# A change to a kernel

A Trainium2 kernel in raw Bass. Each change is traced through the code before it is run; then its result is given, and at the end why.

## The inputs

From the reference program:

~~~python
kernel_name = 'mk_adj_resnorm_d4_adj_r2_a3e782'
~~~

The reference program's inputs, by name, type and shape:

~~~text
x: float32 [64, 128, 128]
adj: float32 [128, 128]
L0_gnn_W1: float32 [256, 128]
L0_gnn_b1: float32 [256]
L0_gnn_g1: float32 [256]
L0_gnn_be1: float32 [256]
L0_gnn_W2: float32 [128, 256]
L0_gnn_b2: float32 [128]
L0_gnn_g2: float32 [128]
L0_gnn_be2: float32 [128]
L1_gnn_W1: float32 [128, 128]
L1_gnn_b1: float32 [128]
L1_gnn_W2: float32 [128, 128]
L1_gnn_b2: float32 [128]
L2_gnn_W_lin: float32 [128, 128]
L2_gnn_W_val: float32 [128, 128]
L2_gnn_a: float32 [4, 32]
L2_gnn_W_out: float32 [128, 128]
L2_gnn_src: int32 [256]
L2_gnn_dst: int32 [256]
L3_gnn_Wg0: float32 [128, 128]
L3_gnn_bg0: float32 [128]
L3_gnn_Wg1: float32 [128, 128]
L3_gnn_bg1: float32 [128]
L3_gnn_Wih: float32 [4, 512, 128]
L3_gnn_Whh: float32 [4, 512, 128]
L3_gnn_bih: float32 [4, 512]
L3_gnn_bhh: float32 [4, 512]
~~~

## The kernel

This version passes the check below. Parts that the changes do not touch are left out, as marked.

~~~python
from contextlib import ExitStack
import numpy as np
import concourse.bass as bass
from concourse import mybir
from concourse.alu_op_type import AluOpType as ALU
FP = mybir.dt.float32
ACT = mybir.ActivationFunctionType
AX = mybir.AxisListType
B, N, D = 64, 128, 128
HID = 256
E = 256
HEADS = 4
DH = D // HEADS
SKIPS = 4
TPG = 4
GW = TPG * D
G = B // TPG
NC0 = HID // 128
EPS = 1e-5
SLOPE = 0.2
COLS = ["b1a", "b1b", "g1a", "g1b", "be1a", "be1b", "b2", "g2", "be2", "l1b1", "l1b2", "bg0", "bg1", "att"]
COL = {name: k for k, name in enumerate(COLS)}
BIH = len(COLS)
BHH = BIH + 4 * SKIPS
NCOL = BHH + 4 * SKIPS
MATS = ["w1a", "w1b", "w2a", "w2b", "l1w1", "l1w2", "wlin", "wval", "wout", "wg0", "wg1"]
MAT = {name: k * 128 for k, name in enumerate(MATS)}
PROBES = 15
PASSES = 3
MID = N // 2
ROUNDS = 2
LEVELS = 7
NUDGE = 1e-10
WY_GAP0 = range(0, 4)
WY_C = {0: 4, 3: 5, 6: 6, 9: 7, 12: 8}
WY_GAP1 = range(9, 12)
WY_D = {0: 12, 3: 13, 6: 14, 9: 15}
assert N == 2 ** LEVELS
CUT = 16
DEFLATE = 2.0 * np.sqrt(2.0) / (8.0 * 2.0 ** -24)
TINY = 1e-30
FAR = 1e30
SMALL, HUGE = 1e-15, 1e15
COUNTED = B // TPG
RUN = 8
RUNS = N // RUN
SETS = [slice(0, B // 2), slice(B // 2, B * 3 // 4), slice(B * 3 // 4, B)]
FIRST, REST = slice(0, B * 3 // 4), slice(B * 3 // 4, B)
L1, L2A, L2B, L3A = 0, G, 2 * G, 3 * G
END = 4 * G + 5
HALF = G // 2
UNIT_B = {1: 4, 2: 8, 3: 8, 4: 8}
BLOCK = 2 * UNIT_B[4] // TPG
UNIT_PAIRS = B // UNIT_B[4] // 2
GATE_FN = [ACT.Sigmoid, ACT.Sigmoid, ACT.Tanh, ACT.Sigmoid]
def build(nc, x, adj, adj_t, cols, mats, wih, whh, edges, out):
    ctx = ExitStack()
    with ctx:
        def sb(name, *shape, dt=FP):
            return ctx.enter_context(nc.sbuf_tensor(name, [N, *shape], dt))
        def sem(name):
            return ctx.enter_context(nc.semaphore(name))
        bank = [ctx.enter_context(nc.psum_tensor(f"bank{k}", [128, 512], FP)) for k in range(8)]
        X = sb("X", B * D)
        H = sb("H", NC0 * B * N)
        V2 = H[:, 0:B * D]
        HT = H[:, B * D:2 * B * D]
        OT = sb("OT", B * N)
# ... lines 69 to 76 left out
        ident = identw[:, 1:N + 1]
# ... lines 78 to 82 left out
        edge_idx = sb("edge_idx", E)
        head_mask = sb("head_mask", HEADS)
        sm = sb("sm", 64)
        AhT = sb("AhT", N)
        RT = sb("RT", 2, N + 1)
        A, unit_cols, XC = RT[:, 0, 0:N], RT[:, 1, 0:N], RT[:, 1, N:N + 1]
        QT = sb("QT", N)
        VB = sb("VB", N)
        VR = [sb(f"VR{h}", N) for h in range(2)]
# ... lines 92 to 95 left out
        WB = sb("WB", N)
# ... lines 97 to 106 left out
        hot = sb("hot", N)
        zup = sb("zup", N)
        Z = sb("Z", N)
        gam = sb("gam", N)
        sg = sb("sg", 96)
        ZT = sb("ZT", N)
        U = sb("U", N)
        UT = sb("UT", N)
        buf = [[sb(f"buf{k}{h}", GW) for h in range(2)] for k in range(3)]
        feed = [sb(f"feed{h}", GW) for h in range(2)]
        wide = [sb(f"wide{h}", 2 * GW) for h in range(2)]
# ... lines 118 to 122 left out
        XY = [buf[1][h][:, 0:2 * N] for h in range(2)]
# ... lines 124 to 144 left out
        both = sb("both", E)
        srcT = sb("srcT", 2, N)
        log_adj = sb("log_adj", E)
        same_f = sb("same_f", E)
        same_b = sb("same_b", E)
        far_f = sb("far_f", E)
        far_b = sb("far_b", E)
        a_blk = sb("a_blk", HEADS)
        le, pr, scf, scb = [OT[:, k * 2 * E:(k + 1) * 2 * E].rearrange("p (c e) -> p c e", c=2) for k in range(4)]
        attn = OT[:, 10 * E:12 * E].rearrange("p (c e) -> p c e", c=2)
        qs = [OT[:, 12 * E + h * GW:12 * E + (h + 1) * GW] for h in range(2)]
        wide2 = [OT[:, 16 * E + h * 2 * GW:16 * E + (h + 1) * 2 * GW] for h in range(2)]
        apad = edge_idx
        bsum = sb("bsum", 4 * SKIPS)
        xs = {w: [[V2[:, (w - 3) * 2048 + (h * w + i) * UNIT_B[w] * (N // w):][:, 0:UNIT_B[w] * (N // w)]
                   for i in range(w)] for h in range(2)] for w in (3, 4)}
        half = sb("half", 2 * UNIT_B[4])
        gate = [OT[:, h * 4 * GW:(h + 1) * 4 * GW].rearrange("p (g c) -> p g c", g=4) for h in range(2)]
        cell = [OT[:, (8 + h) * GW:(9 + h) * GW] for h in range(2)]
# ... lines 164 to 167 left out
        s_mat, s_w, s_edge, s_bis = sem("matrices_in"), sem("lstm_in"), sem("edges_in"), sem("bisected")
# ... lines 169 to 179 left out
        s_ed, s_edp, s_ln = sem("edges_ready"), sem("edges_product"), sem("log_done")
        def stage_sems(prefix, names):
            return {n: sem(f"{prefix}_{n}") for n in names.split()}
        a0 = stage_sems("l0a", "agg agg_copied hid hid_copied centre squared summed step scaled")
        c0 = stage_sems("l0c", "relu mm copied centre squared summed scaled")
        d0 = stage_sems("l0d", "affine tr added")
        f1 = stage_sems("l1", "w_sum w_centred turned turned_copied lin lin_copied ready u normed hid hid_relu val val_copied res added")
        g2 = stage_sems("l2a", "normed tr tr_copied proj q_copied v_copied gath gath_copied lrelu logit")
        x2 = stage_sems("softmax", "padded read exp_in exp attn turned copied")
        h2 = stage_sems("l2b", "vals weighted agg agg_copied res added")
        k3 = stage_sems("l3a", "normed agg agg_copied lin lin_biased lin_relu agg2 agg2_copied lin2 lin2_biased lin2_relu")
        m3 = stage_sems("lstm", "gates ig f gates_read cell tanh_cell h prod xs")
        o3 = stage_sems("out", "tr added stats scaled rstd rstd_step normed_pool normed_act normed_dve")
        wy = stage_sems("wy", "scaled product copied masked")
        block = ctx.enter_context(nc.Block())
        def tile(t, g, k):
            return t[:, bass.ds(g * GW + k * D, D)]
        def group(t, g):
            return t[:, bass.ds(g * GW, GW)]
        def m(name):
            return mat[:, MAT[name]:MAT[name] + 128]
        def c(name):
            return col[:, COL[name]:COL[name] + 1]
        def sc(j):
            return sm[:, j:j + 1]
# ... lines 205 to 207 left out
        def cw(j):
            return colw[:, j:j + 1]
# ... lines 210 to 215 left out
        def win(w, b0, i):
            n = N // w
            return HT.rearrange("p (b t) -> p b t", t=N)[:, bass.ds(b0, UNIT_B[w]), i:i + (n - 1) * w + 1:w]
        def gate_bank(w, h, j):
            if w < SKIPS:
                return bank[4 * (1 - h) + j][:, :]
            return bank[4 + 2 * h + j // 2][:, j % 2 * 256:(j % 2 + 1) * 256]
        def gates_of(i):
            return (0, 2, 3) if i == 0 else (0, 2, 1, 3)
        def out_gate(w, pair, h):
            return gate[h][:, 1 if w == 1 and pair % 2 else 3, :]
        def tanh_of(w, pair, h):
            return hprev[h] if w == 1 and pair % 2 else tcel[h]
        def lin_bank(g):
            return (6, 7, 1, 2, 3, 4, 5)[g % 7]
        def vals_bank(g):
            return 6 if g >= TPG and g % 2 else 2
        def unit(w, pair, i, h):
            return next(f for x, _, _, f in LSTM if x == w) + pair * 2 * w + 2 * i + h
        def copies(w, pair, i, h):
            return (0 if w == 3 else 24) + pair * 2 * w + 2 * i + h
        def cut(t, w):
            n = UNIT_B[w] * (N // w)
            return t[:, 0:n].rearrange("p (b v) -> p b v", b=UNIT_B[w])
        @block.sync
        def _(sp):
            sp.dma_start(adj_sb[:, :], adj).then_inc(s_adj, 16)
            sp.dma_start(adjT_sb[:, :], adj_t).then_inc(s_adj, 16)
            sp.dma_start(col[:, :], cols).then_inc(s_mat, 16)
            sp.dma_start(edge_i[:, :], edges).then_inc(s_edge, 16)
            sp.dma_start(mat[:, :], mats).then_inc(s_mat, 16)
            for k in range(4):
                b0, b1 = k * B // 4, (k + 1) * B // 4
                sp.dma_start(X[:, b0 * D:b1 * D].rearrange("p (b d) -> p b d", d=D),
                             x[b0:b1].rearrange("b n d -> n b d")).then_inc(s_x, 16)
            sp.wait_ge(s_bis, 1)
            sp.dma_start(wih_sb[:, :, :], wih).then_inc(s_w, 16)
            sp.dma_start(whh_sb[:, :, :], whh).then_inc(s_w, 16)
            def store(g):
                sp.dma_start(out[bass.ds(g * TPG, TPG)].rearrange("b n d -> n b d"),
                             group(X, g).rearrange("p (b d) -> p b d", d=D)).then_inc(s_store, 16)
# ... lines 257 to 272 left out
        def _(pool):
# ... lines 274 to 341 left out
            def l0_link(ins):
                l0_steps[0] += 1
                ins.then_inc(a0["step"], 1)
                pool.wait_ge(a0["step"], l0_steps[0])
            def batch_scale(k, width, gamma, beta):
                s1, s2, centre, dev = [tot[:, 2 * j:2 * j + width] for j in range(4)]
                scale, off_ = bnp[:, k:k + width], bnp[:, k + width:k + 2 * width]
                t0, t1 = bnp[:, 8:8 + width], bnp[:, 10:10 + width]
                l0_link(gp.tensor_scalar(s1, s1, 1.0 / (B * N), None, ALU.mult))
                l0_link(gp.tensor_tensor(dev, s1, centre, ALU.add))
                l0_link(gp.tensor_tensor(dev, dev, dev, ALU.mult))
                l0_link(gp.tensor_scalar(s2, s2, 1.0 / (B * N), EPS, ALU.mult, ALU.add))
                l0_link(gp.tensor_tensor(s2, s2, dev, ALU.subtract))
                l0_link(gp.tensor_tensor(t0, s2, half[:, 0:width], ALU.pow))
                l0_link(gp.tensor_tensor(t1, t0, t0, ALU.mult))
                l0_link(gp.tensor_tensor(t1, t1, s2, ALU.mult))
                l0_link(gp.tensor_scalar(t1, t1, -0.5, 1.5, ALU.mult, ALU.add))
                l0_link(gp.tensor_tensor(t0, t0, t1, ALU.mult))
                l0_link(gp.tensor_tensor(scale, gamma, t0, ALU.mult))
                l0_link(gp.tensor_tensor(t1, s1, scale, ALU.mult))
                return gp.tensor_tensor(off_, beta, t1, ALU.subtract)
            pool.wait_ge(s_mat, 2 * 16)
            pool.wait_ge(a0["summed"], 4)
            batch_scale(0, 2, col[:, COL["g1a"]:COL["g1a"] + 2], col[:, COL["be1a"]:COL["be1a"] + 2]
                        ).then_inc(a0["scaled"], 1)
            pool.wait_ge(c0["summed"], 2)
            batch_scale(4, 1, c("g2"), c("be2")).then_inc(c0["scaled"], 1)
            pool.wait_ge(s_bis, 1)
            gp.memset(apad[:, :], 0.0).then_inc(x2["padded"], 1)
            pool.wait_ge(x2["padded"], 1)
            gp.tensor_copy(apad[:, 124:128], a_blk[:, :]).then_inc(x2["padded"], 1)
            done_steps = [0]
            def link(ins):
                done_steps[0] += 1
                ins.then_inc(o3["rstd_step"], 1)
                pool.wait_ge(o3["rstd_step"], done_steps[0])
            def normalise(b):
                gp.tensor_scalar(X[:, b * D:(b + 1) * D], X[:, b * D:(b + 1) * D], mean[:, b:b + 1], rstd[:, b:b + 1],
                                 ALU.subtract, ALU.mult).then_inc(o3["normed_pool"], 1)
            for p in range(UNIT_PAIRS - 1):
                nb = 2 * UNIT_B[4]
                Q = slice(p * nb, (p + 1) * nb)
                me, mo, qe, qo = stx[:, Q, 1], stx[:, Q, 4], stx[:, Q, 2], stx[:, Q, 5]
                pool.wait_ge(o3["stats"], (p + 1) * BLOCK)
                gp.tensor_tensor(lnt[:, 0, Q], me, mo, ALU.subtract).then_inc(o3["rstd_step"], 1)
                gp.tensor_tensor(mean[:, Q], me, mo, ALU.add).then_inc(o3["rstd_step"], 1)
                done_steps[0] += 2
                link(gp.tensor_tensor(lnt[:, 1, Q], qe, qo, ALU.add))
                gp.tensor_tensor(lnt[:, 0, Q], lnt[:, 0, Q], lnt[:, 0, Q], ALU.mult).then_inc(o3["rstd_step"], 1)
                gp.tensor_scalar(mean[:, Q], mean[:, Q], 0.5, None, ALU.mult).then_inc(o3["rstd_step"], 1)
                done_steps[0] += 2
                link(gp.tensor_scalar(lnt[:, 1, Q], lnt[:, 1, Q], 1.0 / D, EPS, ALU.mult, ALU.add))
# ... lines 394 to 405 left out
        CONSTS = 21
        @block.vector
        def _(dve):
# ... lines 409 to 411 left out
            def did(ins):
                n[0] += 1
                ins.then_inc(s_vec, 1)
                return n[0]
            def link(ins):
                dve.wait_ge(s_vec, did(ins))
            def from_pe():
                pes[0] += 1
                dve.wait_ge(s_pe, pes[0])
            def from_sqrt():
                sqs[0] += 1
                dve.wait_ge(s_sqr, sqs[0])
            def from_act():
                acts[0] += 1
                dve.wait_ge(s_act, acts[0])
            def absolute(o, i):
                return v.scalar_tensor_tensor(out=o, in0=i, scalar=-1.0, in1=i, op0=ALU.mult, op1=ALU.max)
            def dot(o, a, b, tmp):
                return v.scalar_tensor_tensor(out=tmp, in0=a, scalar=1.0, in1=b, op0=ALU.mult, op1=ALU.mult,
                                              accum_out=o)
            def axpy(o, a, s, b):
                return v.scalar_tensor_tensor(out=o, in0=a, scalar=s, in1=b, op0=ALU.mult, op1=ALU.add)
# ... lines 434 to 466 left out
            def need(count):
                dve.wait_ge(s_vec, count)
            def finish_norm(Q=slice(0, B)):
                me, mo, qe, qo = stx[:, Q, 1], stx[:, Q, 4], stx[:, Q, 2], stx[:, Q, 5]
                did(v.tensor_tensor(lnt[:, 0, Q], me, mo, ALU.subtract))
                did(v.tensor_tensor(mean[:, Q], me, mo, ALU.add))
                link(v.tensor_tensor(lnt[:, 1, Q], qe, qo, ALU.add))
                did(v.tensor_tensor(lnt[:, 0, Q], lnt[:, 0, Q], lnt[:, 0, Q], ALU.mult))
                did(v.tensor_scalar(mean[:, Q], mean[:, Q], 0.5, None, ALU.mult))
                link(v.tensor_scalar(lnt[:, 1, Q], lnt[:, 1, Q], 1.0 / D, EPS, ALU.mult, ALU.add))
                axpy(lnt[:, 2, Q], lnt[:, 0, Q], 0.25, lnt[:, 1, Q]).then_inc(s_acta, 1)
            def finish_root(Q=slice(0, B)):
                from_act()
                link(v.reciprocal(rstd[:, Q], lnt[:, 3, Q]))
            def normalise(g, signal):
                for k in range(TPG):
                    b = g * TPG + k
                    ins = v.tensor_scalar(tile(X, g, k), tile(X, g, k), mean[:, bass.ds(b, 1)],
                                          rstd[:, bass.ds(b, 1)], ALU.subtract, ALU.mult)
                ins.then_inc(signal, 1)
            seen = [0]
            def row_stats(k=1):
                for b in range(seen[0], min(seen[0] + k, B)):
                    if b % TPG == 0:
                        dve.wait_ge(d0["added"], b // TPG + 1)
                    did(v.bn_stats(stx[:, b, :], X[:, b * D:(b + 1) * D]))
                seen[0] = min(seen[0] + k, B)
            def input_root(Q):
                from_act()
                v.reciprocal(rstd[:, Q], lnt[:, 3, Q]).then_inc(f1["ready"], 1)
            def edges(k):
                if k == 42:
                    dve.wait_ge(f1["w_sum"], 1)
                    axpy(m("l1w1"), bank[5][:, 0:D], -1.0 / D, m("l1w1")).then_inc(f1["w_centred"], 1)
                if k == 2:
                    dve.wait_ge(s_mat, 2 * 16)
                    did(v.tensor_tensor(bsum[:, :], col[:, BIH:BHH], col[:, BHH:NCOL], ALU.add))
                if k == 3:
                    did(v.tensor_scalar(a_blk[:, :], head_mask[:, :], c("att"), None, ALU.mult))
                if k == 4:
                    dve.wait_ge(s_edge, 16)
                    did(v.tensor_copy(ef[:, 0:4], edge_i[:, :]))
                if k == 5:
                    need(n[0])
                    did(v.tensor_scalar(ef[:, 4:5], ef[:, 0:1], float(E), part_idx[:, 0:1], ALU.mult, ALU.add))
                if k == 6:
                    did(v.tensor_scalar(ef[:, 5:6], ef[:, 1:2], float(E), part_idx[:, 0:1], ALU.mult, ALU.add))
                if k == 7:
                    need(n[0])
                    v.tensor_scalar(ef[:, 5:6], ef[:, 5:6], 128.0, None, ALU.add).then_inc(s_ed, 1)
                if k == 11:
                    dve.wait_ge(s_edp, 1)
                    did(v.tensor_copy(key_row, bank[3][:, 0:E]))
                if k == 12:
                    did(v.tensor_copy(b2b[:, :], bank[4][:, 0:D]))
                if k == 13:
                    did(v.tensor_scalar(B0[:, :], bank[4][:, D:2 * D], sc(RS), None, ALU.mult))
                if k == 14:
                    did(v.tensor_scalar(B1T[:, :], bank[4][:, 2 * D:3 * D], c("bg1"), None, ALU.mult))
                if k in (15, 16):
# ... lines 527 to 530 left out
                if k == 17:
                    need(n[0])
                    v.tensor_scalar(perm[:, 0, :], edge_idx[:, :], ef[:, 6:7], None, ALU.is_equal).then_inc(s_ed, 1)
                if k == 18:
                    v.tensor_scalar(perm[:, 1, :], edge_idx[:, :], ef[:, 7:8], None, ALU.is_equal).then_inc(s_ed, 1)
                if k == 23:
                    dve.wait_ge(s_edp, 2)
# ... lines 538 to 567 left out
            for k in range(N - 2):
                J = slice(k + 1, N)
# ... lines 570 to 690 left out
                def chain(ins):
                    count = did(ins)
                    if rnd == ROUNDS - 1:
                        row_stats()
                    need(count)
# ... lines 696 to 711 left out
                def lanes(t, j):
                    return t.rearrange("p d (m j) -> p (d m) j", j=RUN)[:, :, j]
                def both_parts(t):
                    return t.unsqueeze(1).to_broadcast([N, 2, 2 * RUNS])
# ... lines 716 to 871 left out
            def add_and_stats(g, src, ready, signal):
                dve.wait_ge(ready, g + 1)
                v.tensor_tensor(group(X, g), src, group(X, g), ALU.add).then_inc(signal, 1)
                dve.wait_ge(signal, g + 1)
                for k in range(TPG):
                    did(v.bn_stats(stx[:, g * TPG + k, :], tile(X, g, k)))
            def with_row(dst, src, row):
                return v.tensor_tensor(dst.rearrange("p (b d) -> p b d", d=D), src.rearrange("p (b d) -> p b d", d=D),
                                       row[:, :].unsqueeze(1).to_broadcast([N, TPG, D]), ALU.add)
            def norm_sets(t, first):
                for k, at_ in enumerate((HALF, G * 3 // 4, G)):
                    if t == first + at_:
                        need(n[0])
                        finish_norm(SETS[k])
                    if t == first + at_ + 1:
                        finish_root(SETS[k])
            def softmax(part, k):
                if part == 0:
                    dve.wait_ge(s_ln, 1)
                    dve.wait_ge(g2["logit"], (k + 1) * HALF)
                    v.tensor_tensor(le[:, k, :], bank[1][:, 0:E], log_adj[:, :], ALU.add).then_inc(x2["read"], 1)
                    dve.wait_ge(x2["read"], k + 1)
                    did(v.tensor_tensor_scan(scf[:, k, :], far_f[:, :], le[:, k, :], -FAR, ALU.add, ALU.max))
                    link(v.tensor_tensor_scan(scb[:, k, ::-1], far_b[:, ::-1], le[:, k, ::-1], -FAR, ALU.add, ALU.max))
                    link(v.tensor_tensor(scf[:, k, :], scf[:, k, :], scb[:, k, :], ALU.max))
                    v.tensor_tensor(le[:, k, :], le[:, k, :], scf[:, k, :], ALU.subtract).then_inc(x2["exp_in"], 1)
                if part == 1:
                    dve.wait_ge(x2["exp"], k + 1)
                    did(v.tensor_tensor_scan(scf[:, k, :], same_f[:, :], pr[:, k, :], 0.0, ALU.mult, ALU.add))
                    link(v.tensor_tensor_scan(scb[:, k, ::-1], same_b[:, ::-1], pr[:, k, ::-1], 0.0, ALU.mult, ALU.add))
                    link(v.tensor_tensor(scf[:, k, :], scf[:, k, :], scb[:, k, :], ALU.add))
                    did(v.tensor_tensor(scf[:, k, :], scf[:, k, :], pr[:, k, :], ALU.subtract))
                if part == 2:
                    need(n[0])
                    link(v.reciprocal(scb[:, k, :], scf[:, k, :]))
                    v.tensor_tensor(pr[:, k, :], pr[:, k, :], scb[:, k, :], ALU.mult).then_inc(x2["attn"], 1)
                if part == 3:
                    dve.wait_ge(x2["turned"], k + 1)
                    v.tensor_copy(attn[:, :, k * N:(k + 1) * N],
                                  bank[2 if k == 0 else 0][:, 0:E].rearrange("p (c n) -> p c n", c=2)
                                  ).then_inc(x2["copied"], 1)
            for t in range(END):
                norm_sets(t, L1 + 4)
                if t - L1 - 3 in range(G):
                    g = t - L1 - 3
                    dve.wait_ge(f1["val"], g + 1)
                    if g >= 2:
                        dve.wait_ge(f1["res"], g - 1)
                    with_row(buf[2][g % 2][:, :], bank[2][:, :], b2b).then_inc(f1["val_copied"], 1)
                if t - L1 - 4 in range(G):
                    dve.wait_ge(f1["normed"], t - L1 - 3)
                    add_and_stats(t - L1 - 4, bank[3][:, :], f1["res"], f1["added"])
                if t - L2A in range(G):
                    normalise(t - L2A, g2["normed"])
                if t - L2A - 2 in range(G):
                    g = t - L2A - 2
                    dve.wait_ge(g2["proj"], g + 1)
                    if g >= 2:
                        dve.wait_ge(g2["gath"], g - 1)
                    v.tensor_copy(qs[g % 2], bank[5][:, :]).then_inc(g2["q_copied"], 1)
                if t - L2A - 3 in range(G):
                    g = t - L2A - 3
                    dve.wait_ge(g2["gath_copied"], g + 1)
                    v.scalar_tensor_tensor(out=wide[g % 2][:, :], in0=wide[g % 2][:, :], scalar=SLOPE,
                                           in1=wide[g % 2][:, :], op0=ALU.mult, op1=ALU.max).then_inc(g2["lrelu"], 1)
                for k in range(2):
                    softmax(t - (L2A + 4 + HALF * (k + 1)), k)
                norm_sets(t, L2B + 2)
                if t - L2B in range(G):
                    g = t - L2B
                    dve.wait_ge(h2["vals"], g + 1)
                    if g >= 2:
                        dve.wait_ge(h2["agg"], g - 1)
                    if g % HALF == 0:
                        dve.wait_ge(x2["copied"], g // HALF + 1)
                    for k in range(2):
                        ins = v.tensor_tensor(
# ... lines 949 to 968 left out
            def copy_window(w, pair, i, h):
                if w == 3:
                    dve.wait_ge(m3["h"], unit(2, pair, 1, 1) + 1)
                else:
                    dve.wait_ge(m3["h"], unit(3, pair, 2, 1) + 1)
                v.tensor_copy(cut(xs[w][h][i], w), win(w, (pair * 2 + h) * UNIT_B[w], i)).then_inc(m3["xs"], 1)
# ... lines 975 to 987 left out
            def hidden(w, pair, i, h):
                dve.wait_ge(m3["tanh_cell"], unit(w, pair, i, h) + 1)
                dst = cut(hprev[h], w) if i < w - 1 else win(w, (pair * 2 + h) * UNIT_B[w], w - 1)
                v.tensor_tensor(dst, cut(out_gate(w, pair, h), w), cut(tanh_of(w, pair, h), w), ALU.mult).then_inc(m3["h"], 1)
            def residual(g):
                w = slice(g * GW, (g + 1) * GW)
                dve.wait_ge(o3["tr"], g + 1)
                v.tensor_tensor(X[:, w], bank[g % BLOCK][:, :], X[:, w], ALU.add).then_inc(o3["added"], 1)
                dve.wait_ge(o3["added"], g + 1)
            def stats(g, ks):
                for k in ks:
                    b = g * TPG + k
                    ins = v.bn_stats(stx[:, b, :], X[:, b * D:(b + 1) * D])
                if ks[-1] == TPG - 1:
                    ins.then_inc(o3["stats"], 1)
# ... lines 1003 to 1056 left out
        def _(act):
            a = nc.scalar
            asked = [0]
            def ask():
                asked[0] += 1
                act.wait_ge(s_acta, asked[0])
            act.wait_ge(s_sq, 1)
            a.activation(sm[:, SQ:SQ + 2], sm[:, DC:DC + 2], ACT.Sqrt).then_inc(s_sqr, 1)
            def norm_sqrt(Q=slice(0, B)):
                ask()
                a.activation(lnt[:, 3, Q], lnt[:, 2, Q], ACT.Sqrt).then_inc(s_act, 1)
# ... lines 1068 to 1078 left out
            def wy_start():
                act.wait_ge(wy["product"], 1)
                a.activation(NTn, bank[3][:, 0:N], ACT.Copy).then_inc(wy["copied"], 1)
                a.activation(buf[2][1][:, 0:2 * N], bank[3][:, N:3 * N], ACT.Copy)
                a.activation(XY[0][:, 0:N], ident, ACT.Copy)
                a.activation(XY[0][:, N:2 * N], ident, ACT.Copy).then_inc(wy["copied"], 1)
            def wy_keep(h):
                j = h // 2
                act.wait_ge(wy["product"], h + 2)
                if h == 2 * LEVELS:
                    a.activation(G1, bank[3][:, 0:N], ACT.Copy).then_inc(wy["copied"], 1)
                elif h == 2 * LEVELS + 1:
                    a.activation(QT[:, :], bank[4][:, 0:N], ACT.Copy).then_inc(wy["copied"], 1)
                elif h % 2 == 0:
                    a.activation(P1n, bank[3][:, 0:N], ACT.Copy).then_inc(wy["copied"], 1)
                else:
                    a.activation(XY[(j + 1) % 2], bank[4][:, 0:2 * N], ACT.Copy).then_inc(wy["copied"], 1)
            def hid(g, j):
                return H[:, g * GW + j * B * N:g * GW + j * B * N + GW]
# ... lines 1098 to 1174 left out
            def scaled_rows(g):
                act.wait_ge(f1["lin"], g + 1)
                for k in range(TPG):
                    b = g * TPG + k
                    ins = a.activation(tile(HT, g, k), bank[lin_bank(g)][:, k * D:(k + 1) * D], ACT.Copy,
                                       scale=rstd[:, b:b + 1])
                ins.then_inc(f1["lin_copied"], 1)
# ... lines 1182 to 1191 left out
            def norm_sets(t, first):
                for k, at_ in enumerate((HALF, G * 3 // 4, G)):
                    if t == first + at_:
                        norm_sqrt(SETS[k])
            for t in range(END):
                if t - L1 - 2 in range(G):
                    g = t - L1 - 2
                    act.wait_ge(f1["hid"], g + 1)
                    if g >= 2:
                        act.wait_ge(f1["val"], g - 1)
                    a.activation(buf[1][g % 2][:, :], bank[1][:, :], ACT.Relu, bias=c("l1b1")).then_inc(f1["hid_relu"], 1)
                    act.wait_ge(f1["ready"], 3)
                    for k in range(TPG):
                        b = g * TPG + k
                        ins = a.activation(tile(X, g, k), tile(X, g, k), ACT.Identity, scale=rstd[:, b:b + 1],
                                           bias=shift[:, b:b + 1])
                    ins.then_inc(f1["normed"], 1)
                norm_sets(t, L1 + 4)
                if t - L2A - 1 in range(G):
                    g = t - L2A - 1
                    act.wait_ge(g2["tr"], g + 1)
                    if g >= 2:
                        act.wait_ge(g2["proj"], g - 1)
                    a.activation(feed[g % 2][:, :], bank[4][:, :], ACT.Copy).then_inc(g2["tr_copied"], 1)
                if t - L2A - 2 in range(G):
                    g = t - L2A - 2
                    act.wait_ge(g2["proj"], g + 1)
                    a.activation(group(V2, g), bank[6][:, :], ACT.Copy).then_inc(g2["v_copied"], 1)
                if t - L2A - 3 in range(G):
                    g = t - L2A - 3
                    act.wait_ge(g2["gath"], g + 1)
                    if g >= 2:
                        act.wait_ge(g2["logit"], g - 1)
                    for k, half_bank in enumerate((bank[7], bank[0])):
                        ins = a.activation(wide[g % 2][:, k * GW:(k + 1) * GW], half_bank[:, :], ACT.Copy)
                    ins.then_inc(g2["gath_copied"], 1)
                for k in range(2):
                    if t == L2A + 4 + HALF * (k + 1):
                        act.wait_ge(x2["exp_in"], k + 1)
                        a.activation(pr[:, k, :], le[:, k, :], ACT.Exp).then_inc(x2["exp"], 1)
                if t - L2B - 1 in range(G):
                    g = t - L2B - 1
                    act.wait_ge(h2["agg"], g + 1)
                    if g >= 2:
                        act.wait_ge(h2["res"], g - 1)
                    a.activation(buf[0][g % 2][:, :], bank[4][:, :], ACT.Copy).then_inc(h2["agg_copied"], 1)
                norm_sets(t, L2B + 2)
                if t - L3A - 1 in range(G):
                    g = t - L3A - 1
                    act.wait_ge(k3["agg"], g + 1)
                    if g >= 2:
                        act.wait_ge(k3["lin"], g - 1)
                    a.activation(buf[1][g % 2][:, :], bank[0][:, :], ACT.Copy).then_inc(k3["agg_copied"], 1)
                if t - L3A - 2 in range(G):
                    g = t - L3A - 2
# ... lines 1247 to 1277 left out
            def tanh_cell(w, pair, i, h):
                act.wait_ge(m3["cell"], unit(w, pair, i, h) + 1)
                a.activation(cut(tanh_of(w, pair, h), w), cut(cell[h], w), ACT.Tanh).then_inc(m3["tanh_cell"], 1)
# ... lines 1281 to 1312 left out
        def _(pe):
            t = nc.tensor
            asked = [0]
            def ask():
                asked[0] += 1
                pe.wait_ge(s_ask, asked[0])
            def spread(dst, column, sel):
                return t.matmul(dst, column.to_broadcast([N, N]), sel, start=True, stop=True)
            def turn(dst, src):
                return t.transpose(dst, src, ident)
            def turn_col(dst, column):
                return t.transpose(dst, column.to_broadcast([N, N]), ident)
            ask()
            turn_col(bank[0][:, 0:N], sc(DI))
            turn_col(bank[0][:, N:2 * N], sc(DI1)).then_inc(s_pe, 1)
            def edges(k):
                if k == 7:
                    pe.wait_ge(s_ed, 1)
                    turn_col(bank[3][:, 0:N], ef[:, 4:5])
                if k == 8:
                    turn_col(bank[3][:, N:2 * N], ef[:, 5:6])
                if k == 9:
                    pe.wait_ge(s_mat, 2 * 16)
                    turn_col(bank[4][:, 0:N], c("l1b2"))
                    turn_col(bank[4][:, N:2 * N], c("bg0"))
                if k == 10:
                    turn_col(bank[4][:, 2 * N:3 * N], sc(RS)).then_inc(s_edp, 1)
                if k == 18:
                    pe.wait_ge(s_ed, 3)
                if k in (18, 19):
                    t.matmul(bank[3][:, 0:E], ef[:, k - 18:k - 17].to_broadcast([N, N]), perm[:, k - 18, :],
                             start=(k == 18), stop=(k == 19))
# ... lines 1345 to 1359 left out
            for k in range(N - 2):
                J = slice(k + 1, N)
# ... lines 1362 to 1473 left out
            def rows(g):
                return range(g * TPG, (g + 1) * TPG)
            for t_ in range(END):
# ... lines 1477 to 1506 left out
                if t_ - L2A - 1 in range(G):
                    g = t_ - L2A - 1
                    pe.wait_ge(g2["normed"], g + 1)
                    if g:
                        pe.wait_ge(g2["tr_copied"], g)
                    for k, b in enumerate(rows(g)):
                        ins = turn(bank[4][:, k * N:(k + 1) * N], X[:, b * D:(b + 1) * D])
                    ins.then_inc(g2["tr"], 1)
                if t_ - L2A - 2 in range(G):
                    g = t_ - L2A - 2
                    pe.wait_ge(g2["tr_copied"], g + 1)
                    if g:
                        pe.wait_ge(g2["q_copied"], g)
                        pe.wait_ge(g2["v_copied"], g)
                    for k in range(TPG):
                        xt = feed[g % 2][:, k * N:(k + 1) * N]
                        t.matmul(bank[5][:, k * D:(k + 1) * D], xt, m("wlin"), start=True, stop=True)
                        ins = t.matmul(bank[6][:, k * D:(k + 1) * D], xt, m("wval"), start=True, stop=True)
                    ins.then_inc(g2["proj"], 1)
                if t_ - L2A - 3 in range(G):
                    g = t_ - L2A - 3
                    pe.wait_ge(g2["q_copied"], g + 1)
                    if g:
                        pe.wait_ge(g2["gath_copied"], g)
                    else:
                        pe.wait_ge(f1["u"], 1)
                    for k in range(TPG):
                        ins = t.matmul((bank[7], bank[0])[k // 2][:, (k % 2) * E:(k % 2 + 1) * E],
                                       qs[g % 2][:, k * D:(k + 1) * D], both[:, :], start=True, stop=True)
                    ins.then_inc(g2["gath"], 1)
                if t_ - L2A - 4 in range(G):
                    g = t_ - L2A - 4
                    pe.wait_ge(g2["lrelu"], g + 1)
                    if g == 0:
                        pe.wait_ge(x2["padded"], 2)
                        pe.wait_ge(f1["hid_relu"], G)
                    if g == HALF:
                        pe.wait_ge(x2["read"], 1)
                    for k, b in enumerate(rows(g)):
                        i = b % (B // 2)
                        ins = t.matmul(bank[1][:, 0:E], apad[:, 124 - i * HEADS:252 - i * HEADS],
                                       wide[g % 2][:, k * E:(k + 1) * E], start=(i == 0), stop=(i == B // 2 - 1))
                    ins.then_inc(g2["logit"], 1)
                for k in range(2):
                    if t_ == L2A + 7 + HALF * (k + 1):
                        pe.wait_ge(x2["attn"], k + 1)
                        pe.wait_ge(f1["val_copied"] if k == 0 else g2["gath_copied"], G)
                        for ch in range(2):
                            ins = turn(bank[2 if k == 0 else 0][:, ch * N:(ch + 1) * N], pr[:, k, ch * N:(ch + 1) * N])
                        ins.then_inc(x2["turned"], 1)
                if t_ - L2B in range(G):
                    g = t_ - L2B
                    v0 = vals_bank(g)
                    if g == 0:
                        pe.wait_ge(x2["copied"], 1)
                        pe.wait_ge(f1["added"], G)
                    elif g == TPG + 1:
                        pe.wait_ge(g2["v_copied"], G)
                        pe.wait_ge(g2["gath_copied"], G)
                    elif g > TPG:
                        pe.wait_ge(h2["weighted"], g - 1)
                    else:
                        pe.wait_ge(h2["weighted"], g)
                    pe.wait_ge(g2["v_copied"], g + 1)
                    for k in range(2):
                        ins = t.matmul(bank[v0 + k][:, :], dst_hot[:, k * N:(k + 1) * N], group(V2, g),
                                       start=True, stop=True)
                    ins.then_inc(h2["vals"], 1)
                if t_ - L2B - 1 in range(G):
# ... lines 1576 to 1579 left out
                    else:
                        pe.wait_ge(g2["tr_copied"], G)
                    for k in range(TPG):
                        for ch in range(2):
# ... lines 1584 to 1637 left out
            def turn_out(g):
                p = g // BLOCK
                pe.wait_ge(m3["h"], unit(4, p, 3, g % BLOCK * TPG // UNIT_B[4]) + 1)
                if g >= BLOCK:
                    pe.wait_ge(o3["added"], g - BLOCK + 1)
                else:
                    pe.wait_ge(m3["gates_read"], unit(4, 0, 0, 0))
                for k in range(TPG):
                    b = g * TPG + k
                    ins = turn(bank[g % BLOCK][:, k * N:(k + 1) * N], HT[:, b * N:(b + 1) * N])
                ins.then_inc(o3["tr"], 1)
# ... lines 1649 to 1691 left out
def kernel(**inputs):
# ... lines 1693 to 1698 left out
    args = {k: nc.dram_tensor(k, a.shape, _mybir.dt.from_np(a.dtype), kind="ExternalInput").ap()
            for k, a in arrays.items()}
    out = nc.dram_tensor("out", (B, N, D), _mybir.dt.float32, kind="ExternalOutput").ap()
# ... lines 1702 to 1726 left out
~~~

## The check

Each version is built for the chip and then run in the instruction-level simulator with its race detector on. The run must end, and the outputs must be finite and agree with the reference within bounds. A version can fail by a data race, a semaphore race, a deadlock, NaN or inf, wrong values, a read of memory that it has not written, or a refusal by the build. The simulator fills memory that was never written with NaN and refuses most reads of bytes that still belong to an earlier tile.

## Change 1, to the kernel above

~~~diff
--- before.py
+++ after.py
@@ -149,12 +149,14 @@
         same_b = sb("same_b", E)
         far_f = sb("far_f", E)
         far_b = sb("far_b", E)
-        a_blk = sb("a_blk", HEADS)
+        att_row = sb("att_row", D)
+        w_att = sb("w_att", HEADS)
         le, pr, scf, scb = [OT[:, k * 2 * E:(k + 1) * 2 * E].rearrange("p (c e) -> p c e", c=2) for k in range(4)]
+        rows_e = OT[:, 8 * E:10 * E].rearrange("p (c x) -> p c x", c=2)
+        node_att = OT[:, 24 * E:24 * E + B * HEADS]
         attn = OT[:, 10 * E:12 * E].rearrange("p (c e) -> p c e", c=2)
         qs = [OT[:, 12 * E + h * GW:12 * E + (h + 1) * GW] for h in range(2)]
         wide2 = [OT[:, 16 * E + h * 2 * GW:16 * E + (h + 1) * 2 * GW] for h in range(2)]
-        apad = edge_idx
         bsum = sb("bsum", 4 * SKIPS)
         xs = {w: [[V2[:, (w - 3) * 2048 + (h * w + i) * UNIT_B[w] * (N // w):][:, 0:UNIT_B[w] * (N // w)]
                    for i in range(w)] for h in range(2)] for w in (3, 4)}
@@ -184,8 +186,8 @@
         c0 = stage_sems("l0c", "relu mm copied centre squared summed scaled")
         d0 = stage_sems("l0d", "affine tr added")
         f1 = stage_sems("l1", "w_sum w_centred turned turned_copied lin lin_copied ready u normed hid hid_relu val val_copied res added")
-        g2 = stage_sems("l2a", "normed tr tr_copied proj q_copied v_copied gath gath_copied lrelu logit")
-        x2 = stage_sems("softmax", "padded read exp_in exp attn turned copied")
+        g2 = stage_sems("l2a", "normed tr tr_copied proj q_copied v_copied gath weights node node_copied relu logit")
+        x2 = stage_sems("softmax", "rows read exp_in exp attn turned copied")
         h2 = stage_sems("l2b", "vals weighted agg agg_copied res added")
         k3 = stage_sems("l3a", "normed agg agg_copied lin lin_biased lin_relu agg2 agg2_copied lin2 lin2_biased lin2_relu")
         m3 = stage_sems("lstm", "gates ig f gates_read cell tanh_cell h prod xs")
@@ -366,10 +368,6 @@
                         ).then_inc(a0["scaled"], 1)
             pool.wait_ge(c0["summed"], 2)
             batch_scale(4, 1, c("g2"), c("be2")).then_inc(c0["scaled"], 1)
-            pool.wait_ge(s_bis, 1)
-            gp.memset(apad[:, :], 0.0).then_inc(x2["padded"], 1)
-            pool.wait_ge(x2["padded"], 1)
-            gp.tensor_copy(apad[:, 124:128], a_blk[:, :]).then_inc(x2["padded"], 1)
             done_steps = [0]
             def link(ins):
                 done_steps[0] += 1
@@ -501,8 +499,13 @@
                 if k == 2:
                     dve.wait_ge(s_mat, 2 * 16)
                     did(v.tensor_tensor(bsum[:, :], col[:, BIH:BHH], col[:, BHH:NCOL], ALU.add))
-                if k == 3:
-                    did(v.tensor_scalar(a_blk[:, :], head_mask[:, :], c("att"), None, ALU.mult))
+                if k == 43:
+                    need(did(v.tensor_tensor(zup[:, :], m("wlin"), att_row[:, :], ALU.mult)))
+                    did(v.tensor_reduce(hot[:, 0:HEADS], zup[:, :].rearrange("p (h d) -> p h d", d=DH), AX.X, ALU.add))
+                if k == 44:
+                    need(n[0])
+                    v.tensor_scalar(w_att[:, :], hot[:, 0:HEADS], SLOPE / (1.0 - SLOPE), None, ALU.mult
+                                    ).then_inc(g2["weights"], 1)
                 if k == 4:
                     dve.wait_ge(s_edge, 16)
                     did(v.tensor_copy(ef[:, 0:4], edge_i[:, :]))
@@ -517,6 +520,8 @@
                 if k == 11:
                     dve.wait_ge(s_edp, 1)
                     did(v.tensor_copy(key_row, bank[3][:, 0:E]))
+                if k == 11:
+                    did(v.tensor_scalar(att_row[:, :], bank[4][:, 3 * D:4 * D], 1.0 - SLOPE, None, ALU.mult))
                 if k == 12:
                     did(v.tensor_copy(b2b[:, :], bank[4][:, 0:D]))
                 if k == 13:
@@ -888,8 +893,8 @@
             def softmax(part, k):
                 if part == 0:
                     dve.wait_ge(s_ln, 1)
-                    dve.wait_ge(g2["logit"], (k + 1) * HALF)
-                    v.tensor_tensor(le[:, k, :], bank[1][:, 0:E], log_adj[:, :], ALU.add).then_inc(x2["read"], 1)
+                    dve.wait_ge(x2["rows"], k + 1)
+                    v.tensor_tensor(le[:, k, :], bank[3][:, 0:E], log_adj[:, :], ALU.add).then_inc(x2["read"], 1)
                     dve.wait_ge(x2["read"], k + 1)
                     did(v.tensor_tensor_scan(scf[:, k, :], far_f[:, :], le[:, k, :], -FAR, ALU.add, ALU.max))
                     link(v.tensor_tensor_scan(scb[:, k, ::-1], far_b[:, ::-1], le[:, k, ::-1], -FAR, ALU.add, ALU.max))
@@ -923,17 +928,15 @@
                     add_and_stats(t - L1 - 4, bank[3][:, :], f1["res"], f1["added"])
                 if t - L2A in range(G):
                     normalise(t - L2A, g2["normed"])
-                if t - L2A - 2 in range(G):
-                    g = t - L2A - 2
-                    dve.wait_ge(g2["proj"], g + 1)
-                    if g >= 2:
-                        dve.wait_ge(g2["gath"], g - 1)
-                    v.tensor_copy(qs[g % 2], bank[5][:, :]).then_inc(g2["q_copied"], 1)
                 if t - L2A - 3 in range(G):
                     g = t - L2A - 3
-                    dve.wait_ge(g2["gath_copied"], g + 1)
-                    v.scalar_tensor_tensor(out=wide[g % 2][:, :], in0=wide[g % 2][:, :], scalar=SLOPE,
-                                           in1=wide[g % 2][:, :], op0=ALU.mult, op1=ALU.max).then_inc(g2["lrelu"], 1)
+                    w = wide[g % 2][:, :]
+                    dve.wait_ge(g2["relu"], g + 1)
+                    link(v.tensor_tensor(w.rearrange("p (x d) -> p x d", d=D), w.rearrange("p (x d) -> p x d", d=D),
+                                         att_row[:, :].unsqueeze(1).to_broadcast([N, 2 * TPG, D]), ALU.mult))
+                    v.tensor_reduce(rows_e[:, :, g * TPG * HEADS:(g + 1) * TPG * HEADS],
+                                    w.rearrange("p (c x d) -> p c x d", c=2, d=DH), AX.X, ALU.add
+                                    ).then_inc(g2["logit"], 1)
                 for k in range(2):
                     softmax(t - (L2A + 4 + HALF * (k + 1)), k)
                 norm_sets(t, L2B + 2)
@@ -1212,10 +1215,15 @@
                     act.wait_ge(g2["tr"], g + 1)
                     if g >= 2:
                         act.wait_ge(g2["proj"], g - 1)
+                    if g >= 2:
+                        act.wait_ge(g2["node"], g - 1)
                     a.activation(feed[g % 2][:, :], bank[4][:, :], ACT.Copy).then_inc(g2["tr_copied"], 1)
                 if t - L2A - 2 in range(G):
                     g = t - L2A - 2
                     act.wait_ge(g2["proj"], g + 1)
+                    if g >= 2:
+                        act.wait_ge(g2["gath"], g - 1)
+                    a.activation(qs[g % 2], bank[5][:, :], ACT.Copy).then_inc(g2["q_copied"], 1)
                     a.activation(group(V2, g), bank[6][:, :], ACT.Copy).then_inc(g2["v_copied"], 1)
                 if t - L2A - 3 in range(G):
                     g = t - L2A - 3
@@ -1223,8 +1231,13 @@
                     if g >= 2:
                         act.wait_ge(g2["logit"], g - 1)
                     for k, half_bank in enumerate((bank[7], bank[0])):
-                        ins = a.activation(wide[g % 2][:, k * GW:(k + 1) * GW], half_bank[:, :], ACT.Copy)
-                    ins.then_inc(g2["gath_copied"], 1)
+                        ins = a.activation(wide[g % 2][:, k * GW:(k + 1) * GW], half_bank[:, :], ACT.Relu)
+                    ins.then_inc(g2["relu"], 1)
+                    if g % HALF == HALF - 1:
+                        k = g // HALF
+                        act.wait_ge(g2["node"], g + 1)
+                        a.activation(node_att[:, k * N:(k + 1) * N], bank[1][:, k * N:(k + 1) * N], ACT.Copy
+                                     ).then_inc(g2["node_copied"], 1)
                 for k in range(2):
                     if t == L2A + 4 + HALF * (k + 1):
                         act.wait_ge(x2["exp_in"], k + 1)
@@ -1335,6 +1348,7 @@
                     pe.wait_ge(s_mat, 2 * 16)
                     turn_col(bank[4][:, 0:N], c("l1b2"))
                     turn_col(bank[4][:, N:2 * N], c("bg0"))
+                    turn_col(bank[4][:, 3 * N:4 * N], c("att"))
                 if k == 10:
                     turn_col(bank[4][:, 2 * N:3 * N], sc(RS)).then_inc(s_edp, 1)
                 if k == 18:
@@ -1525,32 +1539,41 @@
                     ins.then_inc(g2["proj"], 1)
                 if t_ - L2A - 3 in range(G):
                     g = t_ - L2A - 3
+                    if g == 0:
+                        pe.wait_ge(f1["hid_relu"], G)
+                        pe.wait_ge(g2["weights"], 1)
+                    if g == HALF:
+                        pe.wait_ge(g2["node_copied"], 1)
+                    for k, b in enumerate(rows(g)):
+                        ins = t.matmul(bank[1][:, b * HEADS:(b + 1) * HEADS], feed[g % 2][:, k * N:(k + 1) * N], w_att[:, :],
+                                       start=True, stop=True)
+                    ins.then_inc(g2["node"], 1)
                     pe.wait_ge(g2["q_copied"], g + 1)
                     if g:
-                        pe.wait_ge(g2["gath_copied"], g)
+                        pe.wait_ge(g2["relu"], g)
                     else:
                         pe.wait_ge(f1["u"], 1)
-                    for k in range(TPG):
-                        ins = t.matmul((bank[7], bank[0])[k // 2][:, (k % 2) * E:(k % 2 + 1) * E],
-                                       qs[g % 2][:, k * D:(k + 1) * D], both[:, :], start=True, stop=True)
+                    for k in range(2):
+                        ins = t.matmul((bank[7], bank[0])[k][:, :], both[:, k * N:(k + 1) * N], qs[g % 2],
+                                       start=True, stop=True)
                     ins.then_inc(g2["gath"], 1)
-                if t_ - L2A - 4 in range(G):
-                    g = t_ - L2A - 4
-                    pe.wait_ge(g2["lrelu"], g + 1)
-                    if g == 0:
-                        pe.wait_ge(x2["padded"], 2)
-                        pe.wait_ge(f1["hid_relu"], G)
-                    if g == HALF:
-                        pe.wait_ge(x2["read"], 1)
-                    for k, b in enumerate(rows(g)):
-                        i = b % (B // 2)
-                        ins = t.matmul(bank[1][:, 0:E], apad[:, 124 - i * HEADS:252 - i * HEADS],
-                                       wide[g % 2][:, k * E:(k + 1) * E], start=(i == 0), stop=(i == B // 2 - 1))
-                    ins.then_inc(g2["logit"], 1)
+                for k in range(2):
+                    if t_ == L2A + 3 + HALF * (k + 1):
+                        pe.wait_ge(g2["logit"], (k + 1) * HALF)
+                        pe.wait_ge(g2["node_copied"], k + 1)
+                        if k == 0:
+                            pe.wait_ge(f1["added"], G)
+                        else:
+                            pe.wait_ge(x2["read"], 1)
+                        t.matmul(bank[3][:, 0:E], node_att[:, k * N:(k + 1) * N], both[:, :], start=True, stop=False)
+                        for ch in range(2):
+                            ins = t.matmul(bank[3][:, ch * N:(ch + 1) * N], rows_e[:, ch, k * N:(k + 1) * N], ident,
+                                           start=False, stop=(ch == 1))
+                        ins.then_inc(x2["rows"], 1)
                 for k in range(2):
                     if t_ == L2A + 7 + HALF * (k + 1):
                         pe.wait_ge(x2["attn"], k + 1)
-                        pe.wait_ge(f1["val_copied"] if k == 0 else g2["gath_copied"], G)
+                        pe.wait_ge(f1["val_copied"] if k == 0 else g2["relu"], G)
                         for ch in range(2):
                             ins = turn(bank[2 if k == 0 else 0][:, ch * N:(ch + 1) * N], pr[:, k, ch * N:(ch + 1) * N])
                         ins.then_inc(x2["turned"], 1)
@@ -1562,7 +1585,7 @@
                         pe.wait_ge(f1["added"], G)
                     elif g == TPG + 1:
                         pe.wait_ge(g2["v_copied"], G)
-                        pe.wait_ge(g2["gath_copied"], G)
+                        pe.wait_ge(g2["relu"], G)
                     elif g > TPG:
                         pe.wait_ge(h2["weighted"], g - 1)
                     else:
~~~

### Trace

1. The diff, in order.
- Buffers: `a_blk` and `apad` go. `att_row` [N,128] and `w_att` [N,4] come. `rows_e` is OT columns 8E:10E and `node_att` is OT columns 24E:25E.
- Semaphores: `gath_copied`, `lrelu` and `padded` go. `weights`, `node`, `node_copied`, `relu` and `rows` come.
- Pool: the padding block goes.
- DVE edges: k=3 goes; k=11 writes `att_row` from bank 4; k=43 and 44 build `w_att` through `zup` and `hot`.
- DVE softmax part 0 reads bank 3 instead of bank 1 and waits on `rows`. The q copy moves to ACT. The leaky step becomes a multiply by `att_row` and a `tensor_reduce` into `rows_e`.
- ACT: a `node` wait before `feed`, the q copy, Relu out of banks 7 and 0, and `node_att` copied from bank 1.
- PE: att is turned into bank 4 columns 384:512, node matmuls go to bank 1, gath has swapped operands, and a row stage writes bank 3 at t_ = 27 and 35. Other waits are renamed.

2. Algebra. leaky(x) = SLOPE·x + (1−SLOPE)·relu(x). `att_row` holds att·0.8, and `w_att` is the head sum of wlin·att·0.8 times 0.2/0.8, so 0.2·wlin·att. Node output for batch b is bank 1 columns 4b:4b+4, and half k occupies columns 128k:128k+128. The old slice `apad[:, 124 - i*HEADS:...]` put a_blk at row 4i; the new transposed row is 4i+h as well. The formula matches.

3. Shapes. Gath: lhsT `both[:, k*N:(k+1)*N]` is [n,128 edges] and rhs `qs[g % 2]` is [n,512], giving one full bank. `wide` is then (c=2, k=4, d=128). The reduction view is p,2,16,32, so 2×16 results match `rows_e[:, :, 16g:16g+16]`. Tensor operands are float32 tiles in SBUF or PSUM, each read by an engine that may do so. Columns fit: `rows_e` lies between scb (up to 8E) and attn (from 10E); `node_att` starts where wide2 ends, 24E. Some other OT views are in left-out lines.

4. Is `att_row` ready? PE turns it at k=9, before the k=10 instruction that increments `s_edp`. DVE at k=11 has `dve.wait_ge(s_edp, 1)` first, and the Trainium skill's tensor-engine page says matmuls complete in program order. The k=17 `need(n[0])` covers the write before k=43. k=43 waits for `zup`, k=44 waits for `hot`, and PE waits `weights` 1. Whether `zup` and `hot` hold live data at k=43 lies in left-out lines.

5. Can the new waits form a cycle? Take t=19. ACT copies feed for g=2 after `tr` 3 and `node` 1. PE at 19 does tr 2, proj 1 (needs `tr_copied` 2, from ACT at 18), then node 0, which waits on nothing later from ACT. Gath 0 needs `q_copied` 1, from ACT at 18. Then ACT does q for g=1, relu for g=0, and DVE follows with logit 0. A middle trip, t=27: PE node g=8 waits `node_copied` 1, given by ACT at t=26 after `node` 8. The last, t=34: ACT waits `node` 16, which PE gives before gath 15. No cycle appears.

6. Slots in the same stage. `feed[g % 2]` is released by proj g−1 and node g−1. `qs` is released by gath g−1. `wide` is released by `logit` g−1, incremented by the reduce that reads it. The multiply in place is followed by `link`. Bank 1 is guarded in both directions, through `node` and `node_copied`. These close.

7. Bank 3 in the first half. PE at t_=27 waits `logit` 8, `node_copied` 1 and `f1["added"]` 16, the last L1 reader of bank 3. DVE reads at t=28. Vals begin at t_=32, behind `x2["copied"]` 1, which follows that read in DVE's softmax. The accumulation is sound too: the first matmul starts over all of 0:E, and the two identity matmuls add.

8. Bank 3 in the second half. The row stage runs at t_ = 16+3+16 = 35. L2B = 32, so vals g=0,1,2 have been issued at t_=32,33,34. `vals_bank(g)` is 2 for g<4, and the write is `bank[v0 + k]` for k=0,1, so banks 2 and 3. The question is whether DVE has finished vals g=2 in bank 3 before the row stage overwrites it.

9. The row stage waits `logit` 16, `node_copied` 2 and `x2["read"]` 1. DVE gives `logit` 16 at t=34 from g=15, above the L2B block of that same iteration, where it waits `h2["vals"]` 3 and processes g=2. `node_copied` 2 comes from ACT at t=34 and `read` 1 from t=28. None implies `weighted` 3. The last printed `weighted` wait on PE is `pe.wait_ge(h2["weighted"], g)` with g=2. The body of DVE's weighting and part of PE's agg waits are left out, so this pair rests partly on unseen lines.

10. After the row write comes PE's vals g=3 in the same iteration 35. Its wait is `weighted` 3, then it writes banks 2 and 3. DVE's softmax part 0 for k=1 is at t = 16+4+16 = 36, whereas DVE's weighting of g=3 at t=35 waits `vals` 4. The row sums in bank 3 are therefore replaced by vals before `le[:, 1, :]` is formed, on every schedule.

11. Then vals g=4 at t_=36: `vals_bank(4)` is again 2, and g=TPG takes the `else` arm, waiting `weighted` 4. DVE gives that at t=35, before its softmax read of `bank[3][:, 0:E]` at t=36. The printed vals branch has no wait on `x2["read"]` 2. So PE's write of bank 3 and DVE's read of it have no printed ordering; the PSUM page demands a semaphore guard by bank × quadrant. Previously the logits sat in bank 1, outside the vals banks, so that wait was not needed.

12. Remaining places: PE turns k=1 into bank 0 after `relu` 16, replacing `gath_copied` 16, and vals g=5 takes banks 6 and 7 after the same count. Both match the ACT reads they replace.

13. Weighing. The overwritten second-half logits are wrong on every schedule, but the detector meets unordered bank-3 accesses around iterations 34 to 36, before outputs can be compared. The forecast is a data race on PSUM bank 3 between the PE row and vals writes and the DVE reads, with wrong values as the runner-up.

Verdict before the run: it fails with a data race (chance of passing: 4 in 100).

### Result

The version failed with a data race.

~~~text
PsumBankConflict: PSUM bank conflict (core 0): PE WRITE(bank3) and the earlier DVE READ(bank3) both use PSUM bank 3, partitions 0-31, and nothing orders them: the earlier instruction is DVE instruction #3614 and engine PE is only synchronized with DVE instructions through #3612.
Prior Instruction I-9822 : DVE TensorTensor out=[dt.float32@OT_set+4608:[[8192, 128], [1, 512]]] in=[dt.float32@bank3_set:[[512, 128], [1, 512]], dt.float32@OT_set+2848:[[8192, 128], [1, 16], [0, 32]]] op=AluOpType.mult  update:S[l2b_weighted]++1
Current Instruction I-16026 :  PE Matmult wait:S[softmax_read]>=1 out=[dt.float32@bank3_set:[[512, 128], [1, 256]]] in=[dt.float32@both_set:[[256, 128], [1, 256]], dt.float32@OT_set+6272:[[8192, 128], [1, 128]]] start_tensor_calc=True stop_tensor_calc=False tile_size=(128, 128) tile_position=(0, 0) 
~~~

## Trying a fix

Steps 8 and 9 found it: DVE #3614 is the g=2 weighting read, since 2848 = 2560 + 256 + 2*16, and PE is synchronized through #3612 only. The k=1 rows, waiting softmax_read>=1, need a bank outside the vals pairs; bank 1 is free after `node_copied` 2.

~~~diff
--- before.py
+++ after.py
@@ -895,5 +895,6 @@
                     dve.wait_ge(s_ln, 1)
                     dve.wait_ge(x2["rows"], k + 1)
-                    v.tensor_tensor(le[:, k, :], bank[3][:, 0:E], log_adj[:, :], ALU.add).then_inc(x2["read"], 1)
+                    v.tensor_tensor(le[:, k, :], bank[3 if k == 0 else 1][:, 0:E], log_adj[:, :], ALU.add
+                                    ).then_inc(x2["read"], 1)
                     dve.wait_ge(x2["read"], k + 1)
                     did(v.tensor_tensor_scan(scf[:, k, :], far_f[:, :], le[:, k, :], -FAR, ALU.add, ALU.max))
@@ -1566,7 +1567,8 @@
                         else:
                             pe.wait_ge(x2["read"], 1)
-                        t.matmul(bank[3][:, 0:E], node_att[:, k * N:(k + 1) * N], both[:, :], start=True, stop=False)
+                        row_bank = bank[3 if k == 0 else 1]
+                        t.matmul(row_bank[:, 0:E], node_att[:, k * N:(k + 1) * N], both[:, :], start=True, stop=False)
                         for ch in range(2):
-                            ins = t.matmul(bank[3][:, ch * N:(ch + 1) * N], rows_e[:, ch, k * N:(k + 1) * N], ident,
+                            ins = t.matmul(row_bank[:, ch * N:(ch + 1) * N], rows_e[:, ch, k * N:(k + 1) * N], ident,
                                            start=False, stop=(ch == 1))
                         ins.then_inc(x2["rows"], 1)
~~~

The second row stage overwrites bank 1 only after all 16 node groups were issued and both copies read. DVE reads it at t=36, where the old kernel read its logits from that bank, so later bank 1 writers likely remain ordered. The first half keeps bank 3, because node g=8 already uses bank 1 at t_=27. Remaining risk: `hot` or `zup` may be live at k=43, or an unseen view may overlap `rows_e` or `node_att`. Chance of passing: 84 in 100.

The patched version passed the check.

The run confirms that the patched schedule passes; the patched version was not run on a chip. The patch cures the fault: the second rows and their read share bank 1, as the old logits did, and the first rows stay in bank 3. It gives up no part of the change. The kept `x2["read"]` wait of k=1 is now more order than that bank needs. That later bank 1 writers stay ordered was a guess at left-out lines.

## Why change 1 failed

The deciding rule is order by PSUM bank and quadrant: a PE write must be ordered, by a wait of its own or through another engine, after the DVE read that came before it in that bank and quadrant. It comes from the PSUM page of the Trainium skill and from the check. Before the change the logits sat in bank 1, and the vals matmuls write only banks 2, 3, 6 and 7, so no `weighted` count was needed.

A chip would be harmed (not run): that page describes a collision error and wrong read data when two engines touch one bank and quadrant at once.

The trace in hindsight. Steps 8 and 9 decided it and hold: they named the row write at t_=35, the read of vals g=2 and the missing `weighted` 3. Step 9 rested partly on left-out weighting and agg lines; the message settles that doubt.

Steps 10 and 11 named further faults in bank 3: vals g=3 overwrites the logits, and vals g=4 is unordered with the softmax read. The printed code supports both, but the first run stopped earlier and shows neither. They also rule out a cure by waits alone: vals g=3 held back until `read` 2 would deadlock, since DVE weights g=3 before it gives that count. The patched version has neither fault, since the second rows are in bank 1. The state of `zup` and `hot` at k=43 (step 4) rested on left-out lines; the patched version keeps that code, and its run met no fault there.

To carry over. When a result moves to another PSUM bank, list every writer and reader of that bank over the whole overlap of the pipeline stages, the last trip included. For each neighbour, find the wait that covers its last read, and check that no later write lands before the new result is read.
